# Rank-scatter loop pipelined across its two window halves; unused constants and duplicate stream-merging code removed

A Trainium2 kernel in raw Bass, reviewed for correctness before it was run.

## The reference

~~~python
import numpy as np
import jax
import jax.numpy as jnp
def _softmax(x, axis=-1):
    return jax.nn.softmax(x, axis=axis)
def _gelu(x):
    return jax.nn.gelu(x, approximate=True)
def _silu(x):
    return jax.nn.silu(x)
def _sigmoid(x):
    return jax.nn.sigmoid(x)
def _layernorm(x, axis=-1, eps=1e-05):
    m = jnp.mean(x, axis=axis, keepdims=True)
    v = jnp.var(x, axis=axis, keepdims=True)
    return (x - m) / jnp.sqrt(v + eps)
def _scatter_add(tgt, idx, src, axis=0):
    return tgt.at[idx].add(src)
def _segment_sum(src, seg, n):
    return jax.ops.segment_sum(src, seg, n)
kernel_name = 'mk_gnn_resnorm_d4_gnn_r64_c579d6'
def setup_inputs(seed: int=0):
    np.random.seed(seed)
    _w = jnp.asarray
    def _rec_inputs():
        import jax
        import jax.numpy as jnp
        _gk = jax.random.key(seed)
        x = -0.000202 + 1 * jax.random.normal(jax.random.fold_in(_gk, 1), (100000, 64), jnp.float32)
        src = jax.random.randint(jax.random.fold_in(_gk, 2), (25000,), 0, 100000, jnp.int32)
        dst = jnp.minimum((100000 * jax.random.uniform(jax.random.fold_in(_gk, 3), (25000,)) ** 2.0).astype(jnp.int32), 99999)
        _o = jnp.argsort(dst, stable=True)
        src = src[_o]
        dst = dst[_o]
        edge_attr_2 = -0.000414295 + 0.999828 * jax.random.normal(jax.random.fold_in(_gk, 12), (25000, 2), jnp.float32)
        return (x, src, dst, edge_attr_2)
    x, src, dst, edge_attr_2 = _rec_inputs()
    def _L0_gnn_setup():
        import jax, jax.numpy as jnp
        import numpy as np
        N_NODES = 100000
        N_EDGES = 15625
        DIM = 64
        key = jax.random.key(seed)
        k1, k2, k3, k4, k5, k6 = jax.random.split(key, 6)
        h = jax.random.normal(k1, (N_NODES, DIM), dtype=jnp.float32)
        proj_cosim = jax.random.normal(k2, (DIM, DIM), dtype=jnp.float32) * np.sqrt(2.0 / DIM)
        W_ffn = jax.random.normal(k3, (DIM, DIM), dtype=jnp.float32) * np.sqrt(1.0 / DIM)
        b_ffn = jax.random.normal(k4, (DIM,), dtype=jnp.float32) * 0.01
        src = jax.random.randint(k5, (N_EDGES,), 0, N_NODES, dtype=jnp.int32)
        dst = jax.random.randint(k6, (N_EDGES,), 0, N_NODES, dtype=jnp.int32)
        return {'h': h, 'proj_cosim': proj_cosim, 'W_ffn': W_ffn, 'b_ffn': b_ffn, 'src': src, 'dst': dst}
    _L0_gnn_all = _L0_gnn_setup()
    _L0_gnn_in = {k: v for k, v in _L0_gnn_all.items() if k in ('proj_cosim', 'W_ffn', 'b_ffn')}
    del _L0_gnn_all
    def _L1_gnn_setup():
        import jax, jax.numpy as jnp
        import numpy as np
        K = 3
        SLOPE = 0.01
        N_NODES = 50000
        N_EDGES = 12500
        D_IN = 64
        D_OUT = 64
        E_DIM = 2
        def _moments(z_e, Wm_list):
            moms = [z_e]
            mu = z_e.mean(axis=0, keepdims=True)
            for k in range(2, K + 1):
                mk = jnp.mean((z_e - mu) ** k, axis=0)
                mk = jnp.sign(mk) * jnp.abs(mk) ** (1.0 / k)
                moms.append(mk @ Wm_list[k - 2].T)
            return moms
        key = jax.random.key(seed)
        ks = jax.random.split(key, 10)
        s = 0.1
        return {'h': jax.random.normal(ks[0], (N_NODES, D_IN), dtype=jnp.float32), 'e': jax.random.normal(ks[1], (N_EDGES, E_DIM), dtype=jnp.float32), 'src': jax.random.randint(ks[2], (N_EDGES,), 0, N_NODES), 'dst': jax.random.randint(ks[3], (N_EDGES,), 0, N_NODES), 'W_fc': jax.random.normal(ks[4], (D_OUT, D_IN), dtype=jnp.float32) * s, 'W_attn': jax.random.normal(ks[5], (1, 2 * D_OUT * K + E_DIM), dtype=jnp.float32) * s, 'W_edge': jax.random.normal(ks[6], (E_DIM, E_DIM), dtype=jnp.float32) * s, 'W_e2n': jax.random.normal(ks[7], (D_OUT, E_DIM), dtype=jnp.float32) * s, 'W_m1': jax.random.normal(ks[8], (D_OUT, D_OUT), dtype=jnp.float32) * s, 'W_m2': jax.random.normal(ks[9], (D_OUT, D_OUT), dtype=jnp.float32) * s}
    _L1_gnn_all = _L1_gnn_setup()
    _L1_gnn_in = {k: v for k, v in _L1_gnn_all.items() if k in ('W_fc', 'W_attn', 'W_edge', 'W_e2n', 'W_m1', 'W_m2')}
    del _L1_gnn_all
    def _L2_gnn_setup():
        import jax, jax.numpy as jnp
        import numpy as np
        DIM = 64
        HEADS = 4
        N_NODES = 50000
        N_EDGES = 12500
        NEG_SLOPE = 0.2
        key = jax.random.key(seed)
        k1, k2, k3, k4, k5 = jax.random.split(key, 5)
        meta_x = jax.random.normal(k1, (N_NODES, DIM), dtype=jnp.float32)
        meta_edge_index = jax.random.randint(k2, (2, N_EDGES), 0, N_NODES, dtype=jnp.int64)
        glorot = float(np.sqrt(2.0 / (DIM + HEADS * DIM)))
        W = jax.random.normal(k3, (DIM, HEADS * DIM), dtype=jnp.float32) * glorot
        att_src = jax.random.normal(k4, (1, HEADS, DIM), dtype=jnp.float32) * glorot
        att_dst = jax.random.normal(k5, (1, HEADS, DIM), dtype=jnp.float32) * glorot
        bias = jnp.zeros((DIM,), dtype=jnp.float32)
        return {'meta_x': meta_x, 'meta_edge_index': meta_edge_index, 'W': W, 'att_src': att_src, 'att_dst': att_dst, 'bias': bias}
    _L2_gnn_all = _L2_gnn_setup()
    _L2_gnn_in = {k: v for k, v in _L2_gnn_all.items() if k in ('W', 'att_src', 'att_dst', 'bias')}
    del _L2_gnn_all
    def _L3_gnn_setup():
        import jax, jax.numpy as jnp
        import numpy as np
        N_NODES = 100000
        N_EDGES = 25000
        IN_CH = 64
        OUT_CH = 64
        key = jax.random.key(seed)
        ks = jax.random.split(key, 6)
        x = jax.random.normal(ks[0], (N_NODES, IN_CH), dtype=jnp.float32)
        edge_index = jax.random.randint(ks[1], (2, N_EDGES), 0, N_NODES, dtype=jnp.int64)
        W1 = jax.random.normal(ks[2], (2 * IN_CH, OUT_CH), dtype=jnp.float32) * (1.0 / np.sqrt(2 * IN_CH))
        b1 = jnp.zeros((OUT_CH,), dtype=jnp.float32)
        W2 = jax.random.normal(ks[3], (OUT_CH, OUT_CH), dtype=jnp.float32) * (1.0 / np.sqrt(OUT_CH))
        b2 = jnp.zeros((OUT_CH,), dtype=jnp.float32)
        return {'x': x, 'edge_index': edge_index, 'W1': W1, 'b1': b1, 'W2': W2, 'b2': b2}
    _L3_gnn_all = _L3_gnn_setup()
    _L3_gnn_in = {k: v for k, v in _L3_gnn_all.items() if k in ('W1', 'b1', 'W2', 'b2')}
    del _L3_gnn_all
    return {'x': x, 'src': src, 'dst': dst, 'edge_attr_2': edge_attr_2, 'L0_gnn_proj_cosim': _L0_gnn_in['proj_cosim'], 'L0_gnn_W_ffn': _L0_gnn_in['W_ffn'], 'L0_gnn_b_ffn': _L0_gnn_in['b_ffn'], 'L1_gnn_W_fc': _L1_gnn_in['W_fc'], 'L1_gnn_W_attn': _L1_gnn_in['W_attn'], 'L1_gnn_W_edge': _L1_gnn_in['W_edge'], 'L1_gnn_W_e2n': _L1_gnn_in['W_e2n'], 'L1_gnn_W_m1': _L1_gnn_in['W_m1'], 'L1_gnn_W_m2': _L1_gnn_in['W_m2'], 'L2_gnn_W': _L2_gnn_in['W'], 'L2_gnn_att_src': _L2_gnn_in['att_src'], 'L2_gnn_att_dst': _L2_gnn_in['att_dst'], 'L2_gnn_bias': _L2_gnn_in['bias'], 'L3_gnn_W1': _L3_gnn_in['W1'], 'L3_gnn_b1': _L3_gnn_in['b1'], 'L3_gnn_W2': _L3_gnn_in['W2'], 'L3_gnn_b2': _L3_gnn_in['b2']}
def reference(x, src, dst, edge_attr_2, L0_gnn_proj_cosim, L0_gnn_W_ffn, L0_gnn_b_ffn, L1_gnn_W_fc, L1_gnn_W_attn, L1_gnn_W_edge, L1_gnn_W_e2n, L1_gnn_W_m1, L1_gnn_W_m2, L2_gnn_W, L2_gnn_att_src, L2_gnn_att_dst, L2_gnn_bias, L3_gnn_W1, L3_gnn_b1, L3_gnn_W2, L3_gnn_b2):
    import jax
    import jax.numpy as jnp
    def _L0_gnn_ref(h, proj_cosim, W_ffn, b_ffn, src, dst):
        import jax, jax.numpy as jnp
        import numpy as np
        N_NODES = 100000
        N_EDGES = 15625
        DIM = 64
        n_nodes = h.shape[0]
        h_src = h[src]
        h_dst = h[dst]
        scale = jnp.linalg.norm(h_src) * jnp.linalg.norm(h_dst) + 1e-06
        cosim = h_src * h_dst / scale
        cosim = jax.nn.relu(cosim @ proj_cosim)
        gate = jnp.exp(jnp.clip(cosim.sum(-1, keepdims=True), -5.0, 5.0))
        src_diff = jax.ops.segment_sum(h_src - h_dst, dst, num_segments=n_nodes)
        h_diff = jax.ops.segment_sum(src_diff[src] * gate, dst, num_segments=n_nodes)
        out = jax.nn.relu(h_diff @ W_ffn.T + b_ffn)
        return out
    def _L1_gnn_ref(h, e, src, dst, W_fc, W_attn, W_edge, W_e2n, W_m1, W_m2):
        import jax, jax.numpy as jnp
        import numpy as np
        K = 3
        SLOPE = 0.01
        N_NODES = 50000
        N_EDGES = 12500
        D_IN = 64
        D_OUT = 64
        E_DIM = 2
        def _moments(z_e, Wm_list):
            moms = [z_e]
            mu = z_e.mean(axis=0, keepdims=True)
            for k in range(2, K + 1):
                mk = jnp.mean((z_e - mu) ** k, axis=0)
                mk = jnp.sign(mk) * jnp.abs(mk) ** (1.0 / k)
                moms.append(mk @ Wm_list[k - 2].T)
            return moms
        N = h.shape[0]
        D = W_fc.shape[0]
        z = h @ W_fc.T
        z_src = z[src]
        z_dst = z[dst]
        ex = e @ W_edge.T
        wm = [W_m1, W_m2]
        src_m = _moments(z_src, wm)
        dst_m = _moments(z_dst, wm)
        wa = W_attn[0]
        blk = [wa[i * D:(i + 1) * D] for i in range(2 * K)]
        w_e = wa[2 * K * D:]
        a = z_src @ blk[0] + z_dst @ blk[K] + ex @ w_e
        for k in range(1, K):
            a = a + src_m[k] @ blk[k] + dst_m[k] @ blk[K + k]
        att = jnp.where(a > 0, a, SLOPE * a)
        m = jax.ops.segment_max(att, dst, num_segments=N)
        expv = jnp.exp(att - m[dst])
        denom = jax.ops.segment_sum(expv, dst, num_segments=N)
        w = expv / denom[dst]
        ez = ex @ W_e2n.T
        msg = w[:, None] * (z_src + ez)
        return jax.ops.segment_sum(msg, dst, num_segments=N)
    def _L2_gnn_ref(meta_x, meta_edge_index, W, att_src, att_dst, bias):
        import jax, jax.numpy as jnp
        import numpy as np
        DIM = 64
        HEADS = 4
        N_NODES = 50000
        N_EDGES = 12500
        NEG_SLOPE = 0.2
        N = meta_x.shape[0]
        loops = jnp.arange(N, dtype=meta_edge_index.dtype)
        edge = jnp.concatenate([meta_edge_index, jnp.stack([loops, loops])], axis=1)
        src, dst = (edge[0], edge[1])
        x = (meta_x @ W).reshape(N, HEADS, DIM)
        a_src = jnp.sum(x * att_src, axis=-1)
        a_dst = jnp.sum(x * att_dst, axis=-1)
        logits = a_src[src] + a_dst[dst]
        logits = jax.nn.leaky_relu(logits, NEG_SLOPE)
        seg_max = jax.ops.segment_max(logits, dst, num_segments=N)
        ex = jnp.exp(logits - seg_max[dst])
        seg_sum = jax.ops.segment_sum(ex, dst, num_segments=N)
        alpha = ex / (seg_sum[dst] + 1e-16)
        msg = x[src] * alpha[:, :, None]
        out = jax.ops.segment_sum(msg, dst, num_segments=N)
        return out.mean(axis=1) + bias
    def _L3_gnn_ref(x, edge_index, W1, b1, W2, b2):
        import jax, jax.numpy as jnp
        import numpy as np
        N_NODES = 100000
        N_EDGES = 25000
        IN_CH = 64
        OUT_CH = 64
        src = edge_index[0]
        dst = edge_index[1]
        x_i = x[dst]
        x_j = x[src]
        edge_features = jnp.concatenate([x_i, x_j - x_i], axis=-1)
        h = jax.nn.relu(edge_features @ W1 + b1)
        edge_messages = h @ W2 + b2
        out = jax.ops.segment_max(edge_messages, dst, num_segments=x.shape[0])
        return jnp.where(jnp.isfinite(out), out, jnp.zeros_like(out))
    edge_index = jnp.stack([src, dst])
    x = _layernorm(x + _L0_gnn_ref(x, L0_gnn_proj_cosim, L0_gnn_W_ffn, L0_gnn_b_ffn, src, dst), axis=-1)
    x = _layernorm(x + _L1_gnn_ref(x, edge_attr_2, src, dst, L1_gnn_W_fc, L1_gnn_W_attn, L1_gnn_W_edge, L1_gnn_W_e2n, L1_gnn_W_m1, L1_gnn_W_m2), axis=-1)
    x = _layernorm(x + _L2_gnn_ref(x, edge_index, L2_gnn_W, L2_gnn_att_src, L2_gnn_att_dst, L2_gnn_bias), axis=-1)
    x = _layernorm(x + _L3_gnn_ref(x, edge_index, L3_gnn_W1, L3_gnn_b1, L3_gnn_W2, L3_gnn_b2), axis=-1)
    return x
_drawn_inputs = setup_inputs
def setup_inputs(seed=0):
    import zlib
    import numpy as np
    out = dict(_drawn_inputs(seed))
    spreads = {'L2_gnn_bias': (0.0, 0.1), 'L3_gnn_b1': (0.0, 0.31), 'L3_gnn_b2': (0.0, 0.1)}
    factors = {'edge_attr_2': 8.0,
     'L0_gnn_proj_cosim': 64.0,
     'L0_gnn_b_ffn': 8.0,
     'L1_gnn_W_attn': 3.453,
     'L1_gnn_W_edge': 8.0,
     'L1_gnn_W_e2n': 8.0,
     'L1_gnn_W_m1': 51.824,
     'L1_gnn_W_m2': 64.0,
     'L2_gnn_att_src': 3.618,
     'L2_gnn_att_dst': 21.873}
    for name, (base, spread) in spreads.items():
        noise = np.random.default_rng([zlib.crc32(name.encode()), seed]).standard_normal(out[name].shape)
        drawn = base * np.exp(spread * noise) if base else spread * noise
        out[name] = jnp.asarray(drawn.astype(out[name].dtype))
    for name, factor in factors.items():
        out[name] = (out[name] * factor).astype(out[name].dtype)
    return out
~~~

## The kernel before

This version passed the check below.

Parts that the change does not touch are left out, as marked.

~~~python
import numpy as np
from contextlib import ExitStack
from functools import partial
import concourse.bass as bass
from concourse import mybir
N, D, E = 100000, 64, 25000
SE = 1024
NS = (E + SE - 1) // SE
EP = NS * SE
LASTC = E - (NS - 1) * SE
HW = 512
NG = N // SE
RC = EP // 128
HEADS = 4
EPS = 1e-5
BIG = 3e38
FMAX = 3.4028234663852886e38
PARTS = 3
FAR = 1 << 20
F32, I32, U8, BF16 = mybir.dt.float32, mybir.dt.int32, mybir.dt.uint8, mybir.dt.bfloat16
A = mybir.AluOpType
ACT = mybir.ActivationFunctionType
AX = mybir.AxisListType.X
def supers(eng, body):
    with eng.Fori(0, NS // 2) as i:
        body(2 * i, 0, i + 1, 2 * i + 1)
        body(2 * i + 1, 1, i + 1, 2 * i + 2)
    body(NS - 1, 0, NS // 2 + 1, NS)
def side_by_side(*streams):
    at = [[next(g), i, g] for i, g in enumerate(streams)]
    while at:
        first = min(at, key=lambda x: x[:2])
        try:
            first[0] = next(first[2])
        except StopIteration:
            at.remove(first)
def pairs(eng, *makers):
    with eng.Fori(0, NS // 2) as i:
        side_by_side(*(m(2 * i + par, par, i + 1) for par in range(2) for m in makers))
    side_by_side(*(m(NS - 1, 0, NS // 2 + 1) for m in makers))
def merge(*streams):
    at = [[next(g), i, g] for i, g in enumerate(streams)]
    while at:
        first = min(at, key=lambda x: x[:2])
        yield first[0]
        try:
            first[0] = next(first[2])
        except StopIteration:
            at.remove(first)
def together(*parts):
    return lambda T, s, par, k: merge(*(part(T, s, par, k) for part in parts))
def pipelined(eng, S, *stages):
    def slot(first, i):
        going = []
        for d, stage in reversed(list(enumerate(stages))):
            s = first - d
            if s >= 0 and (i is not None or s < NS):
                at_s, turn = (s, 0) if i is None else (2 * i + s, i)
                if stage is not None:
                    going.append(stage(of(S, s % 2), at_s, s % 2, turn + (s // 2 + 1)))
        side_by_side(*going)
    lead = len(stages) // 2 * 2
    turns = (NS - lead) // 2
    for t in range(lead):
        slot(t, None)
    with eng.Fori(0, turns) as i:
        slot(lead, i)
        slot(lead + 1, i)
    for t in range(lead + 2 * turns, NS + len(stages) - 1):
        slot(t, None)
def of(S, par):
    return lambda name: S(f"{name}{par}")
def settle(eng, sem):
    eng.sem_inc(sem, 1)
def per_row(t):
    return t.rearrange("p (j o) -> p j o", o=1).to_broadcast([128, 8, D])
def rows(t):
    return t.rearrange("p (j f) -> p j f", f=D)
def build(nc, a, out):
    ctx = ExitStack()
    with ctx:
        def sb(name, shape, dt=F32):
            return ctx.enter_context(nc.sbuf_tensor(name, shape, dt))
        def dram(name, shape, dt=F32):
            return nc.dram_tensor(name, shape, dt, kind="Internal").ap()
        class Sems:
            def __init__(self, prefix):
                self.prefix, self.made = prefix, {}
            def __call__(self, name):
                if name not in self.made:
                    self.made[name] = nc.alloc_semaphore(name=self.prefix + name)
# ... lines 92 to 101 left out
        XD = sb("XD", [128, NS * HW])
        XS = sb("XS", [128, NS * HW])
        SAME = sb("SAME", [128, NS * HW], U8)
        MORE = sb("MORE", [128, NS * HW], U8)
# ... lines 106 to 112 left out
        GA = sb("GA", [128, 2, HW])
        GB = sb("GB", [128, 2, HW])
        rank_t = sb("rank_t", [128, 8 * NS], I32)
        NW = 9
        work = sb("work", [128, 2 * NW * HW])
        W = [[work[:, (par * NW + i) * HW:(par * NW + i + 1) * HW] for i in range(NW)] for par in range(2)]
        wk = W[0]
        XN = sb("XN", [128, 2, HW])
        small = sb("small", [128, 2, 64])
        car = sb("car", [128, 1])
        stat = sb("stat", [128, 8, NS])
        red = sb("red", [128, 32])
        ident = sb("ident", [128, 128])
        ones = sb("ones", [128, 128])
        center = sb("center", [128, 128])
        average = sb("average", [128, 128])
        total = sb("total", [128, 128])
        fold = sb("fold", [128, 128])
        proj = sb("proj", [128, 128])
        wffn = sb("wffn", [128, 128])
        wfc = sb("wfc", [128, 128])
        chain = sb("chain", [128, 128])
        wh = [sb(f"wh{h}", [128, 128]) for h in range(HEADS)]
        w1d = sb("w1d", [128, 128])
        w1s = sb("w1s", [128, 128])
        w2 = sb("w2", [128, 128])
        eprj = sb("eprj", [128, 128])
        one_l = sb("one_l", [128, 6])
        two_l = sb("two_l", [128, 32])
        vec = sb("vec", [128, 16])
        XNS = [XN[:, par, :] for par in range(2)]
        SMALL = [small[:, par, :] for par in range(2)]
        P = [ctx.enter_context(nc.psum_tensor(f"P{i}", [128, HW], F32)) for i in range(8)]
        BN = [[P[4 * par][:, :], P[4 * par + 2][:, :], P[4 * par + 3][:, :]] for par in range(2)]
        bff, relub, bias2, bias2c, b1, b2, eps_t, one_t = (vec[:, i:i + 1] for i in range(8))
        spread = sb("spread", [PARTS * 4 * HEADS, (2 * HEADS + 1) * 128], BF16)
        spread_g = lambda g: spread[:, g * 128:(g + 1) * 128]
        spread_all = spread[0:2 * PARTS, 2 * HEADS * 128:(2 * HEADS + 1) * 128]
        weight_rows = [GA[0:PARTS * 4 * HEADS, par, 0:HW // 2].bitcast(BF16) for par in range(2)]
        bias_row = sb("bias_row", [128, D])
        inv_scale, mu_s, mu_d, shift = (vec[:, i:i + 1] for i in range(8, 12))
        grad = sb("grad", [128, 4])
        row_same = sb("row_same", [128, RC])
        row_more = sb("row_more", [128, RC])
        row_neg = sb("row_neg", [128, RC])
        row_last = sb("row_last", [128, RC])
        ends = sb("ends", [128, 2 * HEADS])
        carry = sb("carry", [HEADS, 512])
        carry_in = sb("carry_in", [128, HEADS])
        S = Sems("su_")
# ... lines 163 to 169 left out
        with nc.Block() as block:
# ... lines 171 to 173 left out
            def _(sp):
# ... lines 175 to 178 left out
                for h in range(2):
# ... lines 180 to 184 left out
                    ld(Wsb[lo:hi, :], a["w2l"])
                    for i, name in enumerate(["b_ffn", "bias2", "b1", "b2"]):
                        ld(vec[lo:hi, (0, 2, 4, 5)[i]:(0, 2, 4, 5)[i] + 1], a[name].rearrange("(p o) -> p o", o=1))
                    ld(Wfc_n[:, h * 64:h * 64 + 64], a["wfc"])
                ld(Att, a["att"].rearrange("(o c) -> o c", o=1).to_broadcast([128, 512]))
                ld(bias_row[:, :], a["bias2"].rearrange("(o c) -> o c", o=1).to_broadcast([128, D]))
                ld(Blk, a["blkT"])
                ld(Wed, a["wedge"])
                ld(We2, a["we2nT"])
                ld(we_t, a["we"])
                for k in range(2):
                    for h in range(2):
                        ld(Wmn[:, k, h * 64:h * 64 + 64], a[f"wm{k + 1}"])
                for k, (t, off) in enumerate([(row_same, 0), (row_neg, 1), (row_more, 2)]):
                    ld(t[:, :].bitcast(I32), a["dst_pad"][off:off + EP].rearrange("(p c) -> p c", p=128))
                for i, t in enumerate([ident, center, average, total, fold, ones]):
                    ld(t[:, :], a["const"][:, i * 128:(i + 1) * 128])
                ld(work[0:PARTS * 4 * HEADS, 2560:2560 + (2 * HEADS + 1) * 128], a["spread"])
                ld(src_i[:, :], a["src_l"])
                ld(dst_i[:, :], a["dst_l"])
                ld(seg_i[:, :], a["next_l"])
                sp.wait_ge(S("load"), loads[0])
                sp.sem_inc(S("loaded"), 1)
                sp.wait_ge(S("fill"), 2)
                sp.dma_start(rank.rearrange("(p c) o -> p (c o)", p=80), XS[0:80, 0:N // 80].bitcast(I32)).then_inc(S("init"), 16)
                sp.dma_start(table[0][EP:2 * EP, :].rearrange("(p c) f -> p (c f)", p=128), XD[:, :]).then_inc(S("init"), 16)
                sp.wait_ge(S("init"), 32)
            @block.gpsimd
# ... lines 213 to 218 left out
            def _(dve):
                step = [0]
                def link(ins):
                    step[0] += 1
                    ins.then_inc(S("dve"), 1)
                    dve.wait_ge(S("dve"), step[0])
                for t in [proj, wffn, wfc, w1s, w2, eprj, *wh]:
                    dve.memset(t[:, :], 0.0)
                for t in [one_l, two_l, car]:
                    dve.memset(t[:, :], 0.0)
                dve.memset(stat[:, :, :], 0.0)
                dve.memset(W1a, 0.0)
                link(dve.memset(eps_t, EPS))
                link(dve.memset(one_t, 1.0))
                dve.nop().then_inc(S("zero"), 1)
                dve.wait_ge(S("loaded"), 1)
                dve.wait_ge(S("iota"), 1)
                dve.tensor_copy(spread[:, :], work[0:PARTS * 4 * HEADS, 2560:2560 + (2 * HEADS + 1) * 128])
                link(dve.tensor_tensor(t_i[:, :], dst_i[:, :], seg_i[:, :], A.is_equal))
                link(dve.scalar_tensor_tensor(seg_i[:, :], t_i[:, :], float(FAR), dst_i[:, :], A.mult, A.add))
                link(dve.tensor_scalar(dst_i[:, :], dst_i[:, :], float(N - 1), None, A.min))
                for t in (row_same, row_more):
                    link(dve.tensor_tensor(t[:, :], t[:, :].bitcast(I32), row_neg[:, :].bitcast(I32), A.is_equal))
                link(dve.tensor_scalar(row_neg[:, :], row_same[:, :], -1.0, BIG, A.add, A.mult))
                link(dve.tensor_scalar(row_last[:, :], row_more[:, :], 0.0, None, A.is_equal))
                link(dve.tensor_scalar(relub, bff, 0.0, None, A.max))
                link(dve.tensor_tensor(Asum[:, 0:64], Wsb[:, 0:64], Wsb[:, 64:128], A.add))
                link(dve.tensor_tensor(Asum[:, 64:128], Wsb[:, 128:192], Wsb[:, 192:256], A.add))
                link(dve.memset(Wm, 0.0))
                link(dve.tensor_tensor(Wm[0:64, 0:64], Asum[0:64, 0:64], Asum[0:64, 64:128], A.add))
                link(dve.tensor_tensor(Wm[64:128, 64:128], Asum[64:128, 0:64], Asum[64:128, 64:128], A.add))
                link(dve.scalar_tensor_tensor(IW, Wm, 1.0 / HEADS, ident[:, :], A.mult, A.add))
                for side in range(2):
                    link(dve.tensor_tensor(Pr, Wsb, Att[:, side * 256:(side + 1) * 256], A.mult))
                    link(dve.tensor_reduce(sml[:, side * 4:side * 4 + 4], Pr.rearrange("p (h d) -> p h d", h=HEADS), AX, A.add))
                link(dve.tensor_tensor(sml[:, 8:12], sml[:, 0:4], sml[:, 4:8], A.add))
                for h in range(2):
                    lo, hi = h * 64, h * 64 + 64
                    cols = lambda base: two_l[lo:hi, base + h:base + h + 7:2]
                    link(dve.tensor_copy(cols(0), sml[lo:hi, 0:4]))
                    link(dve.tensor_copy(cols(16), sml[lo:hi, 4:8]))
                    link(dve.tensor_copy(cols(24), sml[lo:hi, 8:12]))
                link(dve.tensor_tensor(w1d[:, :], W1a, w1s[:, :], A.subtract))
                dve.nop().then_inc(S("folded"), 1)
                dve.wait_ge(S("pe"), 1)
                link(dve.tensor_copy(CW, P[0][:, 0:128]))
                for h in range(2):
                    lo, hi = h * 64, h * 64 + 64
                    for c in range(2):
                        link(dve.tensor_copy(one_l[lo:hi, 2 * c + h:2 * c + h + 1], P[1][lo:hi, (0, 3)[c]:(0, 3)[c] + 1]))
                    link(dve.tensor_copy(eprj[lo:lo + 2, lo:hi], P[2][lo:lo + 2, 0:64]))
                    link(dve.tensor_copy(one_l[lo:lo + 2, 4 + h:5 + h], P[2][lo:lo + 2, 64:65]))
                link(dve.tensor_copy(bias2c, P[3][:, 0:1]))
                for k in range(2):
                    link(dve.tensor_copy(grad[:, k:k + 3:2], P[3][:, 4 + 2 * k:6 + 2 * k]))
                dve.nop().then_inc(S("cw"), 1)
                dve.wait_ge(S("pe"), 2)
                link(dve.tensor_copy(chain[:, :], P[4][:, 0:128]))
                link(dve.tensor_reduce(red[:, 0:1], bias_row[:, :], AX, A.add))
                link(dve.tensor_scalar(red[:, 1:2], red[:, 0:1], 1.0 / D, None, A.mult))
                link(dve.tensor_scalar(bias_row[:, :], bias_row[:, :], red[:, 1:2], None, A.subtract))
            @block.tensor
            def _(pe):
                pe.wait_ge(S("folded"), 1)
                pe.matmul(P[0][:, 0:128], center[:, :], IW, start=True, stop=True)
                pe.matmul(P[1][:, 0:6], Wfc_n, Blk, start=True, stop=True)
                for h in range(2):
                    pe.matmul(P[2][64 * h:64 * h + 2, 0:64], Wed, We2, start=True, stop=True)
                    pe.matmul(P[2][64 * h:64 * h + 2, 64:65], Wed, we_t, start=True, stop=True)
                pe.matmul(P[3][:, 0:1], center[:, :], bias2, start=True, stop=True)
                for k in range(2):
                    last = pe.matmul(P[3][:, 4 + 2 * k:6 + 2 * k], Wmn[:, k, :], Blk[:, 1 + k:5 + k:3], start=True, stop=True)
                last.then_inc(S("pe"), 1)
                pe.wait_ge(S("cw"), 1)
                pe.transpose(P[5][:, 0:128], CW, ident[:, :]).then_inc(S("pet"), 1)
                pe.wait_ge(S("cwt"), 1)
                pe.matmul(P[4][:, 0:128], wk[0][:, 0:128], center[:, :], start=True, stop=True).then_inc(S("pe"), 1)
            @block.scalar
            def _(act):
                act.wait_ge(S("pet"), 1)
                act.activation(wk[0][:, 0:128], P[5][:, 0:128], ACT.Copy).then_inc(S("cwt"), 1)
        S.done()
        def at(t, s):
            return t[:, bass.ds(s * HW, HW)]
        def rows_of(t, first):
            return t[bass.ds(first, SE), :].rearrange("(p j) f -> p (j f)", p=128)
        def gather_rounds(pool, S, look, table_k):
            def body(s, par, k, n):
# ... lines 307 to 315 left out
        def transpose4(pe, dst, src):
            for q in range(4):
                ins = pe.transpose(dst[:, q * 128:(q + 1) * 128], src[:, q * 128:(q + 1) * 128], ident[:, :])
            return ins
        def seg_scan(dve, T, k, V, F, m, op0, op1):
# ... lines 321 to 343 left out
        def norm_act(act, T, s, par, k):
# ... lines 345 to 348 left out
            act.wait_ge(T("variance"), k)
            act.activation(small[:, par, 8:16], small[:, par, 0:8], ACT.Sqrt, scale=1.0 / D, bias=eps_t).then_inc(T("deviation"), 1)
        def norm_dve(dve, T, s, par, k, free="stored", count=None):
            yield 2
# ... lines 353 to 376 left out
        BACK = [W[0][5], W[1][5]]
        def pass_back(dve, S, run=None):
# ... lines 379 to 382 left out
            def body(s, par, k, n):
                dve.wait_ge(S(f"back_free{par}"), k)
                settle(dve, S("settled"))
                B = BACK[par]
# ... lines 387 to 409 left out
        def dense_pe1(pe, T, par, c, b):
            VT = W[par][0]
# ... lines 412 to 425 left out
        def root(act, T, par, dst, src, name):
            act.activation(sm(par, dst), sm(par, src), ACT.Sqrt, scale=1.0 / D, bias=eps_t).then_inc(T(name), 1)
        def dense_act1(act, T, par, c, b):
            yield b + 3
# ... lines 430 to 459 left out
        def dense_dve2(dve, T, par, c, b, free=None):
            Y = W[par][2]
# ... lines 462 to 481 left out
        def dense_dve3(dve, T, par, c, b, free=None, m=None, squares=1):
            Y = W[par][2]
# ... lines 484 to 515 left out
        def node_act1(act, T, par, c, m, b):
            yield b + 1
            act.wait_ge(T("xt"), m)
            act.activation(W[par][0], BN[par][0], ACT.Identity, bias=relub).then_inc(T("vt"), 1)
            yield from dense_act1(act, T, par, c, b)
        def node_act(act, T, par, c, m, b):
            yield from node_act1(act, T, par, c, m, b)
            yield from dense_act2(act, T, par, c, b)
            yield from dense_act3(act, T, par, c, b, m)
        def node_load(sp, T, par, m, b, first):
            yield b
            sp.wait_ge(T("xn_free"), m)
            sp.dma_start(XNS[par], rows_of(a["x"], first)).then_inc(T("xn"), 16)
        def node_store(sp, T, par, c, b, first):
            yield b + 15
            sp.wait_ge(T("out_ready"), c)
            sp.dma_start(rows_of(out, first), W[par][3]).then_inc(T("out_stored"), 16)
        NA_ = NG + 1 - 2 * NS
        def is_last(s, base):
# ... lines 535 to 563 left out
        def softmax_rows(block, S, logits, weights, K, slope, own):
            view = lambda i: work[:, i * 1024:i * 1024 + K * RC].rearrange("p (h c) -> p h c", h=K)
            L, T, R, X = (view(i) for i in range(4))
            LO, XO = (g[:, :, :].rearrange("p a c -> p (a c)")[:, 0:K * RC].rearrange("p (h c) -> p h c", h=K) for g in (GA, GB))
# ... lines 568 to 571 left out
            def _(sp):
# ... lines 573 to 577 left out
                for side in range(1 + own):
                    for part in range(PARTS):
                        for h in range(K):
                            row = (part * (1 + own) + side) * K + h
                            sp.dma_start(weights[row, :].rearrange("(p c) -> p c", p=128),
                                         half[side * PARTS + part][:, h * RC:(h + 1) * RC]).then_inc(S("store"), 16)
                sp.wait_ge(S("store"), 16 * K * PARTS * (1 + own))
            rounds = [0]
            @block.vector
            def _(dve):
                step = [0]
                def link(ins):
                    step[0] += 1
                    ins.then_inc(S("dve"), 1)
                    dve.wait_ge(S("dve"), step[0])
                def scan(src, dst, mask, op0, op1, start, down=False):
                    rounds[0] += 1
                    r = rounds[0]
# ... lines 596 to 638 left out
                if own:
                    link(dve.tensor_tensor(XO, XO, R, A.mult))
                for side, w in enumerate((X, XO)[:1 + own]):
                    flat = w.rearrange("p h c -> p (h c)")
                    for part in range(PARTS):
                        link(dve.tensor_copy(half[side * PARTS + part], flat if part == 0 else rest))
                        if part < PARTS - 1:
                            link(dve.tensor_tensor(rest, flat if part == 0 else rest, half[side * PARTS + part], A.subtract))
                dve.nop().then_inc(S("weights"), 1)
            @block.scalar
# ... lines 649 to 654 left out
            def _(pe):
                for r, down in enumerate((False, True, False, True)):
                    pe.wait_ge(S("ends"), r + 1)
                    pe.transpose(P[0][0:K, 0:128], ends[:, 0:K], ident[:, :])
                    pe.transpose(P[0][0:K, 128:256], ends[:, HEADS:HEADS + K], ident[:, :]).then_inc(S("ends_row"), 1)
                    pe.wait_ge(S("carry"), r + 1)
                    src = carry[0:K, 257:385] if down else carry[0:K, 256:384]
                    pe.transpose(P[1][:, 0:K], src, ident[0:K, 0:K]).then_inc(S("carry_in"), 1)
        SM = Sems("m_")
        with nc.Block() as block:
            cols = [work[:, (par * NW + 7) * HW:(par * NW + 8) * HW + 2].bitcast(I32) for par in range(2)]
            @block.gpsimd
            def _(pool):
                def scatter(s, par, k, n):
                    pool.tensor_copy(win[:, par, 0:8], seg_i[:, bass.ds(s * 8, 8)]).then_inc(SM("window"), 1)
                    pool.tensor_copy(win[:, par, 8:16], row_i[:, bass.ds(s * 8, 8)]).then_inc(SM("window"), 1)
                    pool.wait_ge(SM("window"), n * 2)
                    settle(pool, SM("settled"))
                    for j in range(8):
                        pool.indirect_dma_start(rank, bass.IndirectOffsetOnAxis(ap=win[:, par, j:j + 1], axis=0),
                                                win[:, par, 8 + j:9 + j], None, bounds_check=N - 1, oob_is_err=False
                                                ).then_inc(SM(f"scattered{par}"), 16)
                with pool.Fori(0, NS // 2) as i:
                    scatter(2 * i, 0, i + 1, 2 * i + 1)
                    scatter(2 * i + 1, 1, i + 1, 2 * i + 2)
                    pool.wait_ge(SM("scattered0"), 128 * (i + 1))
                    pool.wait_ge(SM("scattered1"), 128 * (i + 1))
                scatter(NS - 1, 0, NS // 2 + 1, NS)
                pool.wait_ge(SM("scattered0"), 128 * (NS // 2 + 1))
            @block.sync
            def _(sp):
                def mask_load(T, s, par, k):
                    yield 0
                    sp.wait_ge(T("cols_free"), k)
                    for h in range(2):
                        sp.dma_start(cols[par][64 * h:64 * h + 64, :],
                                     a["dst_pad"][bass.ds(s * SE + h * HW, HW + 2)].rearrange("(o c) -> o c", o=1)
                                     .to_broadcast([64, HW + 2])).then_inc(T("cols"), 16)
                nodes_sync(sp, SM, NA_, mask_load)
            @block.tensor
            def _(pe):
                nodes_tensor(pe, SM)
            @block.scalar
            def _(act):
                nodes_scalar(act, SM)
            @block.vector
            def _(dve):
                for par in range(2):
                    dve.sem_inc(SM(f"cols_free{par}"), 1)
                def mask(T, s, par, k):
                    yield 0
# ... lines 706 to 710 left out
                    dve.sem_inc(T("cols_free"), 1)
                nodes_vector(dve, SM, mask)
        SM.done()
        SA = Sems("a_")
        with nc.Block() as block:
            @block.gpsimd
            def _(pool):
                def body(s, par, k, n):
# ... lines 719 to 723 left out
                    settle(pool, SA("settled"))
                    for b, (buf, t) in enumerate(((GA, a["x"]), (GB, a["x"]), (None, rank))):
                        for j in range(8):
                            col = (b % 2) * 8 + j
# ... lines 728 to 731 left out
            def streams(eng, edge, node):
                def body(s, par, k, tail=False):
                    T = of(SA, par)
# ... lines 735 to 766 left out
            def _(act):
                def edge(T, s, par, k, c):
# ... lines 769 to 773 left out
                    act.activation(at(XD, s), bank[1], ACT.Copy).then_inc(T("ends"), 1)
                    act.activation(W[par][0], bank[0], ACT.Identity, bias=relub).then_inc(T("vt"), 1)
                    act.activation(W[par][1][0:hi, 0:n_cols], bank[0][0:hi, 0:n_cols], ACT.Square,
                                   accum_out=stat[0:hi, 0, bass.ds(s, 1)]).then_inc(T("sum_s"), 1)
# ... lines 778 to 793 left out
            def _(dve):
# ... lines 795 to 797 left out
                def edge(T, s, par, k, c):
                    V, F = W[par][8], W[par][7]
# ... lines 800 to 810 left out
            def _(sp):
# ... lines 812 to 814 left out
                def edge(T, s, par, k, c):
# ... lines 816 to 818 left out
                    for i in range(3):
                        sp.dma_start(rows_of(table[i + 1], s * SE + EP), W[par][3 + i]).then_inc(T("out_stored"), 16)
                def node(T, par, k, j, c, m, b, first):
                    yield from node_load(sp, T, par, m, b - 10, first)
                    yield from node_store(sp, T, par, c, b, first)
# ... lines 824 to 828 left out
        SB = Sems("b_")
        with nc.Block() as block:
# ... lines 831 to 849 left out
            def _(pe):
                pe.wait_ge(SB("sums"), 1)
                pe.matmul(P[0][:, 0:2], ones[:, :], red[:, 0:2], start=True, stop=True).then_inc(SB("all"), 1)
            @block.scalar
            def _(act):
# ... lines 855 to 858 left out
        with nc.Block() as block:
# ... lines 860 to 863 left out
            def _(dve):
                def gate(T, s, par, k):
# ... lines 866 to 868 left out
                    dve.wait_ge(T("logit"), k)
                    dve.tensor_scalar(W[par][2], P[4 * par + 1][:, :], -5.0, 5.0, A.max, A.min).then_inc(T("clipped"), 1)
                def sums(T, s, par, k):
                    V, F = W[par][8], W[par][7]
# ... lines 873 to 884 left out
            def _(pe):
                for par in range(2):
                    pe.sem_inc(S0(f"slot_free{par}"), 1)
                def gate(T, s, par, k):
# ... lines 889 to 893 left out
                    pe.wait_ge(T("relu"), k)
                    pe.matmul(bank, total[:, :], W[par][1], start=True, stop=True).then_inc(T("logit"), 1)
                def sums(T, s, par, k):
                    bank = P[4 * par][:, :]
# ... lines 898 to 907 left out
            def _(act):
# ... lines 909 to 915 left out
                def sums(T, s, par, k):
                    yield 3
                    act.wait_ge(T("ffn_mm"), k)
                    act.activation(W[par][3], P[4 * par][:, :], ACT.Relu, bias=bff).then_inc(T("ffn"), 1)
                pipelined(act, S0, gate, sums, partial(norm_act, act))
            @block.sync
# ... lines 922 to 974 left out
        with nc.Block() as block:
            @block.vector
            def _(dve):
# ... lines 978 to 993 left out
                def stream(s, par, k):
                    T = of(S2, par)
# ... lines 996 to 1031 left out
            def _(pe):
                pe.wait_ge(S2("sums"), 1)
                pe.matmul(P[0][:, 0:2], fold[:, :], red[:, 0:2], start=True, stop=True).then_inc(S2("folded"), 1)
                pe.wait_ge(S2("means"), 1)
                pe.matmul(P[1][:, 0:2], wfc[:, :], red[:, 2:4], start=True, stop=True).then_inc(S2("mu"), 1)
                pe.wait_ge(S2("mu_ready"), 1)
                def stream(s, par, k):
                    T = of(S2, par)
# ... lines 1040 to 1045 left out
                    pe.wait_ge(T("eat"), k * 32)
                    pe.matmul(bank[2][0:2, :], one_l[:, 4:6], W[par][1], start=False, stop=True).then_inc(T("logit"), 1)
                    yield 3
                    pe.wait_ge(T("logit"), k)
# ... lines 1050 to 1053 left out
                pe.wait_ge(S2("moment_sums"), 1)
                pe.matmul(P[0][:, 4:8], fold[:, :], red[:, 4:8], start=True, stop=True).then_inc(S2("moments"), 1)
                pe.wait_ge(S2("weighted"), 1)
                pe.matmul(P[0][:, 8:9], total[:, :], red[:, 28:29], start=True, stop=True).then_inc(S2("shifted"), 1)
            @block.scalar
            def _(act):
                def stream(s, par, k):
                    T = of(S2, par)
# ... lines 1062 to 1073 left out
            def _(sp):
                for par in range(2):
                    sp.sem_inc(S2(f"row_free{par}"), 1)
                def stream(s, par, k):
                    T = of(S2, par)
# ... lines 1079 to 1089 left out
        SF = Sems("f_")
# ... lines 1091 to 1094 left out
        with nc.Block() as block:
# ... lines 1096 to 1106 left out
            def _(pe):
                pe.wait_ge(S3("start"), 1)
                def message(T, s, par, k):
# ... lines 1110 to 1113 left out
                    pe.matmul(P[4 * par + 1][:, :], spread_all, weight_rows[par][0:2 * PARTS, :], start=True, stop=True).then_inc(T("weights_fm"), 1)
                    pe.matmul(P[4 * par][:, :], eprj[:, :], W[par][1], start=False, stop=True).then_inc(T("message"), 1)
                pipelined(pe, S3, None, message, partial(norm_pe, pe), partial(back_pe, pe))
            @block.vector
            def _(dve):
# ... lines 1119 to 1125 left out
                def message(T, s, par, k):
                    V, F = W[par][8], W[par][7]
# ... lines 1128 to 1146 left out
        with nc.Block() as block:
# ... lines 1148 to 1183 left out
            def _(sp):
                for par in range(2):
                    sp.sem_inc(S4(f"row_free{par}"), 1)
                def stream(s, par, k):
                    T = of(S4, par)
# ... lines 1189 to 1198 left out
        SI = Sems("i_")
# ... lines 1200 to 1203 left out
        WB = lambda par, g: P[4 * par + (1, 2, 1, 2, 3, 2, 3, 2)[g]][:, :]
        with nc.Block() as block:
# ... lines 1206 to 1215 left out
            def _(dve):
                zero_carry(dve, S5)
                def message(T, s, par, k):
                    F, V = W[par][7], W[par][8]
# ... lines 1220 to 1227 left out
                    dve.wait_ge(T("head_sum"), 2 * HEADS * k)
                    dve.scalar_tensor_tensor(V, P[4 * par + 1][:, :], bias2, F, A.add, A.add).then_inc(T("v"), 1)
                    dve.wait_ge(T("v"), k)
                    dve.tensor_tensor(W[par][4], V, at(XD, s), A.add).then_inc(T("u"), 1)
# ... lines 1232 to 1271 left out
        with nc.Block() as block:
            @block.gpsimd
            def _(pool):
                def gather(s, par, k):
# ... lines 1276 to 1279 left out
                    for j in range(8):
                        pool.indirect_dma_start(GA[:, par, j * D:(j + 1) * D], None, table[3],
                                                bass.IndirectOffsetOnAxis(ap=win[:, par, j:j + 1], axis=0)
                                                ).then_inc(S6(f"gathered{par}"), 16)
                def scatter(s, par, k):
                    pool.wait_ge(S6(f"emb{par}"), k)
                    pool.tensor_copy(win[:, par, 8:16], seg_i[:, bass.ds(s * 8, 8)]).then_inc(S6(f"seg_window{par}"), 1)
                    pool.wait_ge(S6(f"seg_window{par}"), k)
                    settle(pool, S6("settled"))
                    for j in range(8):
                        pool.indirect_dma_start(out, bass.IndirectOffsetOnAxis(ap=win[:, par, 8 + j:9 + j], axis=0),
                                                W[par][6][:, j * D:(j + 1) * D], None, bounds_check=N - 1, oob_is_err=False
                                                ).then_inc(S6(f"scattered{par}"), 16)
                gather(0, 0, 1)
                gather(1, 1, 1)
# ... lines 1295 to 1302 left out
                scatter(NS - 1, 0, NS // 2 + 1)
                pool.wait_ge(S6("scattered0"), 128 * (NS // 2 + 1))
                pool.wait_ge(S6("scattered1"), 128 * (NS // 2))
            @block.vector
            def _(dve):
                zero_carry(dve, S6, -BIG)
                def stream(T, s, par, k):
# ... lines 1310 to 1316 left out
                    seg_scan(dve, T, k, P[4 * par], MX, NEG, A.add, A.max)
                    dve.tensor_scalar(MX, MX, b2, None, A.add).then_inc(T("b2"), 1)
                    dve.wait_ge(T("b2"), k)
                    dve.tensor_scalar(FIN, MX, -FMAX, FMAX, A.max, A.min).then_inc(T("clipped"), 1)
                    dve.wait_ge(T("clipped"), k)
                    dve.tensor_tensor(FIN.bitcast(I32), FIN, MX, A.is_equal).then_inc(T("finite"), 1)
# ... lines 1323 to 1330 left out
            def _(pe):
                for par in range(2):
                    pe.sem_inc(S6(f"slot_free{par}"), 1)
                def stream(T, s, par, k):
# ... lines 1335 to 1337 left out
                    transpose4(pe, bank[0], GA[:, par, :]).then_inc(T("fm"), 1)
                    pe.matmul(bank[1], w1d[:, :], at(XD, s), start=True, stop=False)
                    pe.wait_ge(T("fm"), k)
                    pe.sem_inc(T("slot_free"), 1)
                    yield 2
                    pe.wait_ge(T("fm_kept"), k)
                    pe.matmul(bank[1], w1s[:, :], W[par][1], start=False, stop=True).then_inc(T("hidden_mm"), 1)
                    yield 4
                    pe.wait_ge(T("hidden"), k)
# ... lines 1347 to 1352 left out
            def _(act):
                def stream(T, s, par, k):
# ... lines 1355 to 1358 left out
                    act.wait_ge(T("hidden_mm"), k)
                    act.activation(W[par][2], P[4 * par + 1][:, :], ACT.Relu, bias=b1).then_inc(T("hidden"), 1)
                pipelined(act, S6, stream, partial(norm_act, act))
def kernel(**inputs):
    import concourse.bacc as bacc
    from concourse.bass_utils import run_bass_kernel_spmd
    x = {k: np.ascontiguousarray(v) for k, v in inputs.items()}
    src, dst = x["src"], x["dst"]
    pad = EP - E
    src_p = np.concatenate([src, np.zeros(pad, np.int32)])
    dst_p = np.concatenate([np.full(1, -1, np.int32), dst, np.full(pad, N, np.int32), np.full(1, N + 1, np.int32)])
    def columns(v):
        return np.ascontiguousarray(v.reshape(NS, 2, 4, 128).transpose(3, 0, 2, 1).reshape(128, NS * 8))
    half = np.kron(np.eye(2, dtype=np.float32), np.ones((D, D), np.float32))
    eye = np.eye(128, dtype=np.float32)
    const = np.concatenate([eye, eye - half / D, half / D, half, np.kron(np.ones((2, 2), np.float32), np.eye(D, dtype=np.float32)),
                            np.ones((128, 128), np.float32)], axis=1).astype(np.float32)
    row = np.arange(PARTS * 4 * HEADS)[:, None]
    to_half = row % 2 == np.arange(128)[None] // D
    spread = np.concatenate([to_half & (row // 2 % (2 * HEADS) == g) for g in range(2 * HEADS)] + [to_half], axis=1)
    attr = np.zeros((2, EP), np.float32)
    attr[:, :E] = x["edge_attr_2"].T
    wa = x["L1_gnn_W_attn"][0]
    arrays = {
        "x": x["x"], "src_l": columns(src_p), "dst_l": columns(dst_p[1:EP + 1]), "next_l": columns(dst_p[2:EP + 2]),
        "dst_pad": dst_p, "attr": attr, "const": const, "spread": spread.astype(np.float32),
        "proj": x["L0_gnn_proj_cosim"], "wffnT": x["L0_gnn_W_ffn"].T, "b_ffn": x["L0_gnn_b_ffn"],
        "wfcT": x["L1_gnn_W_fc"].T, "wfc": x["L1_gnn_W_fc"], "blkT": wa[:6 * D].reshape(6, D).T, "we": wa[6 * D:].reshape(2, 1),
        "wedge": x["L1_gnn_W_edge"], "we2nT": x["L1_gnn_W_e2n"].T, "wm1": x["L1_gnn_W_m1"], "wm2": x["L1_gnn_W_m2"],
        "w2l": x["L2_gnn_W"], "att": np.concatenate([x["L2_gnn_att_src"].ravel(), x["L2_gnn_att_dst"].ravel()]),
        "bias2": x["L2_gnn_bias"],
        "w1a": x["L3_gnn_W1"][:D], "w1b": x["L3_gnn_W1"][D:], "b1": x["L3_gnn_b1"], "w2": x["L3_gnn_W2"], "b2": x["L3_gnn_b2"],
    }
    nc = bacc.Bacc("TRN2", target_bir_lowering=False, num_devices=1)
    given, aps = {}, {}
    for name, v in arrays.items():
        v = np.ascontiguousarray(v)
        given[f"in_{name}"] = v
        aps[name] = nc.dram_tensor(f"in_{name}", v.shape, mybir.dt.from_np(v.dtype), kind="ExternalInput").ap()
    out = nc.dram_tensor("out_x", [N, D], F32, kind="ExternalOutput").ap()
# ... lines 1399 to 1401 left out
~~~

## The change

The rank scatter on GpSimd used to drain both halves of its index window at the end of every trip. It now waits only for the earlier batch of the half about to be refilled, so one half's DMAs stay in flight while the other half is prepared. The first batch of each half is peeled out of the loop, and both halves are drained at the end. The change also drops the constants `average`, `one_t` and `bias2c` with the work that produced them, and expresses `side_by_side` through `merge`.

~~~diff
--- before.py
+++ after.py
@@ -25,20 +25,8 @@
     with eng.Fori(0, NS // 2) as i:
         body(2 * i, 0, i + 1, 2 * i + 1)
         body(2 * i + 1, 1, i + 1, 2 * i + 2)
     body(NS - 1, 0, NS // 2 + 1, NS)
-def side_by_side(*streams):
-    at = [[next(g), i, g] for i, g in enumerate(streams)]
-    while at:
-        first = min(at, key=lambda x: x[:2])
-        try:
-            first[0] = next(first[2])
-        except StopIteration:
-            at.remove(first)
-def pairs(eng, *makers):
-    with eng.Fori(0, NS // 2) as i:
-        side_by_side(*(m(2 * i + par, par, i + 1) for par in range(2) for m in makers))
-    side_by_side(*(m(NS - 1, 0, NS // 2 + 1) for m in makers))
 def merge(*streams):
     at = [[next(g), i, g] for i, g in enumerate(streams)]
     while at:
         first = min(at, key=lambda x: x[:2])
@@ -46,8 +34,15 @@
         try:
             first[0] = next(first[2])
         except StopIteration:
             at.remove(first)
+def side_by_side(*streams):
+    for _ in merge(*streams):
+        pass
+def pairs(eng, *makers):
+    with eng.Fori(0, NS // 2) as i:
+        side_by_side(*(m(2 * i + par, par, i + 1) for par in range(2) for m in makers))
+    side_by_side(*(m(NS - 1, 0, NS // 2 + 1) for m in makers))
 def together(*parts):
     return lambda T, s, par, k: merge(*(part(T, s, par, k) for part in parts))
 def pipelined(eng, S, *stages):
     def slot(first, i):
@@ -124,9 +119,8 @@
         red = sb("red", [128, 32])
         ident = sb("ident", [128, 128])
         ones = sb("ones", [128, 128])
         center = sb("center", [128, 128])
-        average = sb("average", [128, 128])
         total = sb("total", [128, 128])
         fold = sb("fold", [128, 128])
         proj = sb("proj", [128, 128])
         wffn = sb("wffn", [128, 128])
@@ -143,9 +137,9 @@
         XNS = [XN[:, par, :] for par in range(2)]
         SMALL = [small[:, par, :] for par in range(2)]
         P = [ctx.enter_context(nc.psum_tensor(f"P{i}", [128, HW], F32)) for i in range(8)]
         BN = [[P[4 * par][:, :], P[4 * par + 2][:, :], P[4 * par + 3][:, :]] for par in range(2)]
-        bff, relub, bias2, bias2c, b1, b2, eps_t, one_t = (vec[:, i:i + 1] for i in range(8))
+        bff, relub, bias2, b1, b2, eps_t = (vec[:, i:i + 1] for i in (0, 1, 2, 4, 5, 6))
         spread = sb("spread", [PARTS * 4 * HEADS, (2 * HEADS + 1) * 128], BF16)
         spread_g = lambda g: spread[:, g * 128:(g + 1) * 128]
         spread_all = spread[0:2 * PARTS, 2 * HEADS * 128:(2 * HEADS + 1) * 128]
         weight_rows = [GA[0:PARTS * 4 * HEADS, par, 0:HW // 2].bitcast(BF16) for par in range(2)]
@@ -196,9 +190,9 @@
                     for h in range(2):
                         ld(Wmn[:, k, h * 64:h * 64 + 64], a[f"wm{k + 1}"])
                 for k, (t, off) in enumerate([(row_same, 0), (row_neg, 1), (row_more, 2)]):
                     ld(t[:, :].bitcast(I32), a["dst_pad"][off:off + EP].rearrange("(p c) -> p c", p=128))
-                for i, t in enumerate([ident, center, average, total, fold, ones]):
+                for i, t in enumerate([ident, center, total, fold, ones]):
                     ld(t[:, :], a["const"][:, i * 128:(i + 1) * 128])
                 ld(work[0:PARTS * 4 * HEADS, 2560:2560 + (2 * HEADS + 1) * 128], a["spread"])
                 ld(src_i[:, :], a["src_l"])
                 ld(dst_i[:, :], a["dst_l"])
@@ -228,9 +222,8 @@
                     dve.memset(t[:, :], 0.0)
                 dve.memset(stat[:, :, :], 0.0)
                 dve.memset(W1a, 0.0)
                 link(dve.memset(eps_t, EPS))
-                link(dve.memset(one_t, 1.0))
                 dve.nop().then_inc(S("zero"), 1)
                 dve.wait_ge(S("loaded"), 1)
                 dve.wait_ge(S("iota"), 1)
                 dve.tensor_copy(spread[:, :], work[0:PARTS * 4 * HEADS, 2560:2560 + (2 * HEADS + 1) * 128])
@@ -267,9 +260,8 @@
                     for c in range(2):
                         link(dve.tensor_copy(one_l[lo:hi, 2 * c + h:2 * c + h + 1], P[1][lo:hi, (0, 3)[c]:(0, 3)[c] + 1]))
                     link(dve.tensor_copy(eprj[lo:lo + 2, lo:hi], P[2][lo:lo + 2, 0:64]))
                     link(dve.tensor_copy(one_l[lo:lo + 2, 4 + h:5 + h], P[2][lo:lo + 2, 64:65]))
-                link(dve.tensor_copy(bias2c, P[3][:, 0:1]))
                 for k in range(2):
                     link(dve.tensor_copy(grad[:, k:k + 3:2], P[3][:, 4 + 2 * k:6 + 2 * k]))
                 dve.nop().then_inc(S("cw"), 1)
                 dve.wait_ge(S("pe"), 2)
@@ -284,9 +276,8 @@
                 pe.matmul(P[1][:, 0:6], Wfc_n, Blk, start=True, stop=True)
                 for h in range(2):
                     pe.matmul(P[2][64 * h:64 * h + 2, 0:64], Wed, We2, start=True, stop=True)
                     pe.matmul(P[2][64 * h:64 * h + 2, 64:65], Wed, we_t, start=True, stop=True)
-                pe.matmul(P[3][:, 0:1], center[:, :], bias2, start=True, stop=True)
                 for k in range(2):
                     last = pe.matmul(P[3][:, 4 + 2 * k:6 + 2 * k], Wmn[:, k, :], Blk[:, 1 + k:5 + k:3], start=True, stop=True)
                 last.then_inc(S("pe"), 1)
                 pe.wait_ge(S("cw"), 1)
@@ -664,24 +655,27 @@
         with nc.Block() as block:
             cols = [work[:, (par * NW + 7) * HW:(par * NW + 8) * HW + 2].bitcast(I32) for par in range(2)]
             @block.gpsimd
             def _(pool):
-                def scatter(s, par, k, n):
+                def scatter(s, par, k, n, wait=True):
+                    if wait:
+                        pool.wait_ge(SM(f"scattered{par}"), 128 * (k - 1))
                     pool.tensor_copy(win[:, par, 0:8], seg_i[:, bass.ds(s * 8, 8)]).then_inc(SM("window"), 1)
                     pool.tensor_copy(win[:, par, 8:16], row_i[:, bass.ds(s * 8, 8)]).then_inc(SM("window"), 1)
                     pool.wait_ge(SM("window"), n * 2)
                     settle(pool, SM("settled"))
                     for j in range(8):
                         pool.indirect_dma_start(rank, bass.IndirectOffsetOnAxis(ap=win[:, par, j:j + 1], axis=0),
                                                 win[:, par, 8 + j:9 + j], None, bounds_check=N - 1, oob_is_err=False
                                                 ).then_inc(SM(f"scattered{par}"), 16)
-                with pool.Fori(0, NS // 2) as i:
-                    scatter(2 * i, 0, i + 1, 2 * i + 1)
-                    scatter(2 * i + 1, 1, i + 1, 2 * i + 2)
-                    pool.wait_ge(SM("scattered0"), 128 * (i + 1))
-                    pool.wait_ge(SM("scattered1"), 128 * (i + 1))
+                for par in range(2):
+                    scatter(par, par, 1, par + 1, wait=False)
+                with pool.Fori(0, NS // 2 - 1) as i:
+                    for par in range(2):
+                        scatter(2 * i + 2 + par, par, i + 2, 2 * i + 3 + par)
                 scatter(NS - 1, 0, NS // 2 + 1, NS)
                 pool.wait_ge(SM("scattered0"), 128 * (NS // 2 + 1))
+                pool.wait_ge(SM("scattered1"), 128 * (NS // 2))
             @block.sync
             def _(sp):
                 def mask_load(T, s, par, k):
                     yield 0
@@ -1370,9 +1364,9 @@
     def columns(v):
         return np.ascontiguousarray(v.reshape(NS, 2, 4, 128).transpose(3, 0, 2, 1).reshape(128, NS * 8))
     half = np.kron(np.eye(2, dtype=np.float32), np.ones((D, D), np.float32))
     eye = np.eye(128, dtype=np.float32)
-    const = np.concatenate([eye, eye - half / D, half / D, half, np.kron(np.ones((2, 2), np.float32), np.eye(D, dtype=np.float32)),
+    const = np.concatenate([eye, eye - half / D, half, np.kron(np.ones((2, 2), np.float32), np.eye(D, dtype=np.float32)),
                             np.ones((128, 128), np.float32)], axis=1).astype(np.float32)
     row = np.arange(PARTS * 4 * HEADS)[:, None]
     to_half = row % 2 == np.arange(128)[None] // D
     spread = np.concatenate([to_half & (row // 2 % (2 * HEADS) == g) for g in range(2 * HEADS)] + [to_half], axis=1)
~~~

## The check

The check is the build for the chip, then a run in the instruction-level simulator with its race detector on. The run must end, and the outputs must be finite and agree with the reference within bounds. The ways it can end:

A. it passes
B. a data race: two accesses to the same memory (SBUF, PSUM or DRAM) that nothing orders, a PSUM bank conflict among them
C. a semaphore race: a wait that different increments can meet, or an increment or clear that is not ordered with a wait and can change what the wait sees
D. deadlock or hang: instructions wait on each other for ever, whether the build finds the cycle, the simulator stops, or the run times out
E. NaN or inf turns up in an output or on the way
F. wrong values: finite, but they differ from the reference by more than the check allows
G. a read of memory that was never written or still holds another tile's data, or an access out of bounds
H. the build refuses the kernel: no space, an operand or instruction that the hardware rules do not allow, or a check of the builder such as low-precision accumulation
I. the chip stops the program with an error

## The review, before the run

**Scatter trips.** E = 25000 and SE = 1024 give NS = 25 and NS // 2 = 12.
- The prologue runs s = 0 and 1 with n = 1 and 2.
- The loop makes 11 trips with s = 2i+2+par, so s = 2..23, k = i+2 = 2..12 and n = 2i+3+par = 3..24.
- The tail runs s = 24, par 0, k = 13, n = 25.

Every super-batch appears once, and `s * 8` ends at column 200 = 8·NS.

**Reuse of `win`.** GpSimd copies write `win[:, par, 0:16]`, and eight indirect DMAs read it as both index and data. The refill is guarded by `pool.wait_ge(SM(f"scattered{par}"), 128 * (k - 1))`. Each batch adds 8·16 = 128, and exactly k−1 batches of that parity have been issued by then. The wait therefore asks for everything outstanding on that semaphore, and a partial count from a newer batch cannot satisfy it. The tail waits for 128·12 on parity 0, which is the prologue plus 11 trips. The unguarded prologue writes each half for the first time in this block, as the old first trip did.

**`window` semaphore.** There are two increments per batch, and `wait_ge(SM("window"), n * 2)` asks for the full running total, 2 up to 50. The copies have finished before any DMA uses them.

**Overlap in flight.** Parity 1 of one batch can now overlap parity 0 of the next. That is still at most 16 DMAs, as before. The writes into `rank` are disjoint: `seg_i` gains `FAR` wherever the next destination is equal, so only the last edge of each destination stays in bounds. The final padding entry has index N, above `bounds_check=N - 1`. Concurrent writes into `rank` from both halves already existed in the passing version.

**End of block.** The final waits are 128·13 on `scattered0` and 128·12 on `scattered1`. Parity 1 has 1 + 11 = 12 batches. The added `scattered1` wait replaces the one lost from the loop, so `SM.done()` and the later gather from `rank` see finished DMAs.

**`side_by_side`.** Draining `merge` runs the same `min`, then `next`, in the same order. An empty list of streams still does nothing, and a stream that never yields would have failed before too. Every engine's instruction order is unchanged.

**Constants.** `const` is now eye, center, half, fold, ones, and the loader list is `[ident, center, total, fold, ones]`. The five 128-column blocks line up. The load wait uses the counter `loads[0]`.

**`vec`.** The indices `(0, 1, 2, 4, 5, 6)` match the loads into columns 0, 2, 4 and 5, `relub` in 1 and `eps_t` in 6. Columns 3 and 7 are now unwritten, and no visible line reads them. The values in columns 8..11 are untouched.

**Setup ordering.** `link` counts its own steps, so removing two linked instructions shifts both the count and the waits. `S("zero")` still follows the linked `eps_t` memset, which comes after the memsets of `proj` through `W1a`. Both `grad` matmuls into P[3] remain, the second still carries the `S("pe")` increment, and `grad` reads columns 4..7 only.

**Least trust.** The removed names could still be used in lines not shown, which would stop the build with a name error. The visible code argues against that. The norms use `scale=1.0 / D`, which fits `total` and not `average`. The edge path adds `bias2`. The centred bias exists separately as `bias_row`, which is shaped for row-major data. A smaller doubt is the subtraction `k - 1` on a loop-register expression; it is plain affine arithmetic like the `2 * i + 1` used elsewhere.

**Numerics.** No surviving arithmetic changes. `rank` receives the same values at the same addresses.

Chances: A 91, B 2, C 2, D 1, E 0.5, F 1, G 0.5, H 1.5, I 0.5.

Forecast: A.

## The result

The version passed the check.

## Which parts matter

Each of these was run through the same check:

- the change without its part at lines 677 to 1374 (from `with pool.Fori(0, NS // 2) as i:`) of the kernel before: passed the check

## Why

The version passed. With E = 25000 and SE = 1024, NS is 25 and NS // 2 is 12.

**Refilling `win`.** The copies into `win[:, par, 0:16]` overwrite indices and data that eight indirect DMAs read. The guard is `pool.wait_ge(SM(f"scattered{par}"), 128 * (k - 1))`. A batch adds 8·16 = 128, and at that wait exactly k−1 batches of that parity have been issued. The wait asks for every increment outstanding, so no later batch can fill the count. The page "DMA: Bandwidth & Descriptors" of the Trainium skill warns of the opposite case, where a later DMA's early increments satisfy a wait meant for an earlier one. One semaphore shared by both halves, with a threshold short of the total, would open that hole. A threshold one batch too low would let a copy overwrite a window still being read. Neither was run.

**Trip counts.** The prologue does s = 0 and 1, the loop's 11 trips do s = 2 to 23, and the tail does s = 24. The `window` totals run 2, 4, ..., 50 and match `n * 2`. Leaving the loop at `NS // 2` trips would add s = 24 and 25, and s = 25 starts at column 200 of `seg_i` and `row_i`, which have `NS * 8` = 200 columns (not run).

**End of the block.** The old loop waited for `scattered1` in every trip. The new one does not wait for the last parity-1 batch, s = 23. The added `pool.wait_ge(SM("scattered1"), 128 * (NS // 2))` does, with 1 + 11 = 12 batches. With it and the `scattered0` wait, no scatter is in flight when the next block gathers from `rank`.

**Overlapping writes to `rank`.** `seg_i` gets `FAR` added wherever the next destination is equal, so each row in bounds has one writer.

**Constants.** The five blocks in `const` match `[ident, center, total, fold, ones]`. `merge`, when drained, keeps the order of `side_by_side`.

**The partial run.** It leaves out lines 677 to 1374, which covers the old scatter loop and, counted from the last hunk's header, the `const` line at 1374. It passed. For the loop this is expected: the new leading wait with the old loop asks for 128·i, already met by the old trailing waits.

For the constants it is a surprise. Read literally, that run loads five blocks from a six-block array, so `total` receives `half / D`, `fold` receives `half`, and `ones` receives the fold matrix. The check did not object.

A possible reason, not run: `ones` and `total` would both give results about 64 times smaller, which may cancel in the gate. In the reference, the moments add one scalar to every L1 logit, and softmax removes that except through the leaky slope.

So the check's pass is weak evidence for the constant layout, and the count of blocks is what supports it. No run broke any guard, so the need for each one rests on the code alone.

## On a chip

The pass gives no timing, so whether the extra overlap saves anything on a chip is not shown. The scatter should not depend on DMA order: the Trainium skill's page "DMA: Bandwidth & Descriptors" says nothing orders DMAs across the 16 engines and that scatter indices must be unique within one DMA, and the code keeps one in-bounds writer per row. That the chip drops the `FAR` and padding indices as the simulator does rests on `bounds_check=N - 1, oob_is_err=False` alone.

## The review in hindsight

The forecast was right. What decided it was the count at `pool.wait_ge(SM(f"scattered{par}"), 128 * (k - 1))`: "The wait therefore asks for everything outstanding on that semaphore". The review also saw that the added `scattered1` wait replaces the one lost from the loop.

One supporting argument was loose: "The norms use `scale=1.0 / D`, which fits `total` and not `average`." The `Sqrt` in `norm_act` reads `small[:, par, 0:8]`, eight values per partition. The scale shows that sums arrive there rather than means, but no printed line ties them to `total`. The conclusion that `average` is unused does not depend on it, since the build passed.

The review checked the block order of `const` by counting columns. That was the right method, since the partial run suggests the outputs might not have exposed a mismatch.

## What to carry to other kernels

When a drain at the end of each trip becomes a wait before each buffer's next use, check three counts: the wait must ask for every increment issued so far on that buffer's semaphore, the peeled first uses must be included, and each buffer's last batch must be complete before its results are used after the loop. When blocks are removed from a packed constant array, match the packer and the loader column by column. A passing output check may not cover this: here a run that, read literally, paired a six-block packer with a five-block loader also passed.
